# A change to a kernel

A Trainium2 kernel in raw Bass. Each change is traced through the code before it is run; then its result is given, and at the end why.

## The inputs

From the reference program:

~~~python
kernel_name = 'mk_sandwich_d1_jaxref_r8_31ab17'
~~~

The reference program's inputs, by name, type and shape:

~~~text
L0_attn_x: float32 [8, 256, 256]
L0_attn_w_qkv: float32 [3072, 256]
L0_attn_w_o: float32 [256, 2048]
L0_attn_qn_g: float32 [128]
L0_attn_qn_b: float32 [128]
L0_attn_kn_g: float32 [128]
L0_attn_kn_b: float32 [128]
L0_ffn_gate_w: float32 [8, 256]
L0_ffn_w_gate: float32 [8, 256, 176]
L0_ffn_w_up: float32 [8, 256, 176]
L0_ffn_w_down: float32 [8, 176, 256]
L0_ffn_shgate_w: float32 [256]
L0_ffn_shw_gate: float32 [256, 352]
L0_ffn_shw_up: float32 [256, 352]
L0_ffn_shw_down: float32 [352, 256]
~~~

## The kernel

This version passes the check below. Parts that the changes do not touch are left out, as marked.

~~~python
from contextlib import ExitStack
import concourse.bass as bass
from concourse import mybir
ALU = mybir.AluOpType
ACT = mybir.ActivationFunctionType
AXX = mybir.AxisListType.X
F32 = mybir.dt.float32
F32R = mybir.dt.float32r
NB = 8
S = 256
HID = 256
H = 16
HKV = 4
D = 128
NE = 8
# ... lines 16 to 21 left out
NG = NB * HKV
NU = 2 * NG
NHEAD = NB * H
# ... lines 25 to 27 left out
TOPK = 2
NTOK = NB * S
NLIST = NE * NTOK
NRT = (TOPK * NTOK - NE) // 128 + NE
NBEHIND = NRT - TOPK * NTOK // 128
NROW = NLIST + 128 * NBEHIND
RW = HID + 4
TOK2, SLOT1, WDIFF, WSEC = range(HID, RW)
NSH = 2 * HE
SHUP = 2 * NSH
NKT = 3
SWN = 2 * SHUP + NKT * HID
SWPART = [(0, SHUP), (SHUP, 2 * SHUP), (2 * SHUP, SWN)]
HA, HP = 128, 256
EA = 2 * NSH
EB = EA + HID
EH = EB + HID
ELO = EH
# ... lines 46 to 53 stand in the diff
ITEM.update({R0 + j: ("R", j) for j in range(NRT)})
# ... lines 55 to 72 stand in the diff
LATE = LS + 6
STEPS = NHEAD + LATE + 2
QFIRST = 6
MEAN = {(2, 0): 2, (2, 1): 3, (3, 0): 6, (3, 1): 7}
CENTRE = {(2, 0): 4, (2, 1): 4, (3, 0): 8, (3, 1): 8}
HI = {(2, 0): 4, (2, 1): 5, (3, 0): 8, (3, 1): 9}
LO = {(2, 0): 5, (2, 1): 6, (3, 0): 9, (3, 1): 10}
WOS = [5, 6, 7, 8, 9, 10, 11, 12]
ZERO = 16
SWHI = [120, 121, 131]
PARTS = [(0, 512, 0, 4), (512, 768, 4, 5)]
ROUNDS = [(0, 3), (3, 2)]
def is_head(s, lag):
    return 0 <= s - LS - lag < NHEAD
def span(t):
    return slice(128 * t, 128 * t + 128 * (t + 1))
def program(nc, x_d, wqkv_d, wo_d, gb_d, sw_d, ew_d, cs_d, const_d, route_d, spare_d, out_d):
    with ExitStack() as ctx:
# ... lines 91 to 96 left out
        def f(ap):
            return ap.bitcast(F32)
# ... lines 99 to 103 left out
        W = sb("W", [128, 32256], F32R)
# ... lines 105 to 138 left out
        pQ = pb("pQ", 1024)
# ... lines 140 to 142 left out
        pA = pb("pA", 512)
# ... lines 144 to 159 left out
        ew_raw = [part(ropes, z * EH, EH) for z in range(3)]
# ... lines 161 to 167 left out
        for c, (a, b) in enumerate(CHUNKS):
# ... lines 169 to 189 left out
        EAT = 2 * SWN
        ew = [part(W, EAT + x * EW, EW) for x in range(NE)]
# ... lines 192 to 198 left out
        ractb = [part(ropes, YRING * HID + i * HP, HP) for i in range(2)]
        yl = [part(stage, 0, 1024), part(stage, 1024, 1024), part(ropes, 0, 1024), part(ropes, 1024, 1024),
              part(ropes, 2048, 1024), part(ropes, 3648, 1024), part(stage, 2048, 1024), part(stage, 3072, 1024)]
        yl = [y.rearrange("p (t c) -> p t c", t=2) for y in yl]
        oh = sb("oh", [128, NT, NE], F32R)
        csum = sb("csum", [128, len(CHUNKS), NE], F32R)
        uptri = sb("uptri", [128, 128], F32R)
        one = sb("one", [128, 2], F32R)
        ones = one[:, 0:1].to_broadcast([128, 128])
        rw = sb("rw", [128, 2, 2, NR], F32R)
        slots = sb("slots", [128, TOPK, NT], mybir.dt.uint32)
        st2 = sb("st2", [128, 2, 6])
        mv2 = sb("mv2", [128, 4, 2, 2])
        lr2 = sb("lr2", [128, 4, 2])
        nb2 = sb("nb2", [128, 4, 2])
        pX2 = [pQ[:, 512 * z:512 * z + 256] for z in range(2)]
        pR = [pQ[:, 512 * z:512 * z + NSH] for z in range(2)]
# ... lines 216 to 222 stand in the diff
        pU = pS[0][:, 0:NSH]
        pAT = pP[:, 0:384]
        pD = pO[:, 0:256]
        pRT = pA[:, 0:256]
        pY = pS[1][:, 0:256]
        s_dx = [sem(f"s_dx{b}") for b in range(NB // 2 + 1)]
        s_dwq = [sem(f"s_dwq{i}") for i in range(5)]
        s_dconst, s_dtab = sem("s_dconst"), sem("s_dtab")
        s_dwo = [sem("s_dwo0"), sem("s_dwo1")]
        s_dsw, s_droute, s_zeroed = sem("s_dsw"), sem("s_droute"), sem("s_zeroed")
        s_dew = [sem(f"s_dew{z}") for z in range(2)]
        s_scat = sem("s_scat")
        s_dxg = [sem(f"s_dxg{z}") for z in range(4)]
        s_dys = [sem(f"s_dys{z}") for z in range(YRING)]
        s_dyl = [sem(f"s_dyl{p}") for p in range(NPAIR)]
        s_out = sem("s_out")
        s_ln1T, s_qkT, s_pT, s_ln2T, s_hU, s_xT, s_uT, s_rT = (
# ... lines 240 to 244 left out
        s_wmean_a, s_wqhi, s_spread, s_wohi, s_swhi, s_ewhi = (
            sem(n) for n in ("s_wmean_a", "s_wqhi", "s_spread", "s_wohi", "s_swhi", "s_ewhi"))
# ... lines 247 to 255 left out
        s_t2, s_v, s_qT, s_masked, s_max, s_rinv, s_PT, s_aT, s_wo = (
            sem(n) for n in ("s_t2", "s_v", "s_qT", "s_masked", "s_max", "s_rinv", "s_PT", "s_aT", "s_wo"))
# ... lines 258 to 260 left out
        s_ones, s_route, s_oh, s_csum, s_gap, s_chain, s_placed, s_slots, s_list = (
            sem(n) for n in ("s_ones", "s_route", "s_oh", "s_csum", "s_gap", "s_chain", "s_placed", "s_slots",
                             "s_list"))
        s_logit, s_ewlo_d, s_ewhalf, s_uact, s_ulo, s_xlo, s_ract, s_rlo = (
            sem(n) for n in ("s_logit", "s_ewlo_d", "s_ewhalf", "s_uact", "s_ulo", "s_xlo", "s_ract", "s_rlo"))
# ... lines 266 to 269 left out
        s_add, s_mul, s_rope, s_swlo, s_ewlo_p, s_shalf, s_zrow, s_weq, s_wsel, s_ysum = (
            sem(n) for n in ("s_add", "s_mul", "s_rope", "s_swlo", "s_ewlo_p", "s_shalf", "s_zrow", "s_weq",
# ... lines 272 to 278 left out
        def wait_ewlo(e, x):
            low_d = sorted(ELO_D.values())
            if x in low_d:
                e.wait_ge(s_ewlo_d, low_d.index(x) + 1)
            else:
                e.wait_ge(s_ewlo_p, [y for y in range(NE) if y not in low_d].index(x) + 1)
        def wait_place(e, x):
            if x < 3:
                e.wait_ge(s_qkv, 4 * NG)
            elif x < 7:
                e.wait_ge(s_oproj, (NHEAD - 12, NHEAD - 4, NHEAD, NHEAD)[x - 3])
            else:
                e.wait_ge(s_pv, NHEAD // 2)
# ... lines 292 to 297 left out
        def _(e):
# ... lines 299 to 321 left out
            for y in range(5):
                r = slice(y * NROW // 640, (y + 1) * NROW // 640)
# ... lines 324 to 328 left out
            def load_ew(x):
                if x >= 2:
                    e.wait_ge(s_dew[x % 2], 16 * (x // 2))
                if x < 3:
                    e.wait_ge(s_rope, NU)
                else:
                    wait_ewlo(e, x - 3)
                    e.wait_ge(s_ewhalf, x - 2)
                e.dma_start(ew_raw[x % 3], ew_d[:, x * EH:(x + 1) * EH]).then_inc(s_dew[x % 2], 16)
# ... lines 338 to 364 left out
        def _(e):
# ... lines 366 to 370 left out
            def ln1_T(b):
# ... lines 372 to 376 left out
                else:
                    e.wait_ge(s_aT, 8 * (b - 1))
                for kk in range(2):
                    for t in range(2):
                        p = e.transpose(pA[:, kk * 256 + t * 128:kk * 256 + t * 128 + 128],
                                        hrow[:, t, kk * 128:kk * 128 + 128], ident)
                p.then_inc(s_ln1T, 1)
            def qkv(u, y):
# ... lines 385 to 389 left out
                if u > 0 and y == 0:
                    e.wait_ge(s_t2, 2 * u - 1)
                if u > 0 and y == 1:
                    e.wait_ge(s_v, u)
                for kk in range(2):
# ... lines 395 to 398 left out
                    p = mm3(pQ[:, c0:c1], [hT[:, b % 2, i, kk, t * 128:t * 128 + 128] for i in range(2)],
# ... lines 400 to 432 left out
            def pv(i):
                G = i // 2
                out = pA[:, :].rearrange("p (j c) -> p j c", j=2)
                e.wait_ge(s_PT, 2 * i + 2)
                if i % 2 == 0:
                    e.wait_ge(s_v, 2 * G + 2)
                if i > 0:
                    e.wait_ge(s_aT, i)
# ... lines 441 to 446 left out
                if 2 * i + 13 == 119:
                    e.wait_ge(s_placed, 1)
# ... lines 449 to 451 left out
            def out_proj(n):
                b, h = divmod(n, H)
                if n % 2 == 0:
                    e.wait_ge(s_aT, n // 2 + 1)
                if b == 0:
                    e.wait_ge(s_wo, h // 2 + 1)
                elif h == 0:
                    e.wait_ge(s_osb, b)
                for t in range(2):
                    c = 256 * (n % 2) + 128 * t
                    p = mm3(pO[:, 256 * t:256 * t + 256], [aT[:, y, c:c + 128] for y in range(2)],
                            [WO[:, y, h, :] for y in range(2)], h == 0 and t == 0, t == 1)
                p.then_inc(s_oproj, 1)
            def ln2_T(b):
                e.wait_ge(s_h2row, 2 * b + 2)
                if b == NB - 2:
                    e.wait_ge(s_t2, 2 * NU)
# ... lines 469 to 474 stand in the diff
                                        rows[:, 2 * b + t, kk * 128:kk * 128 + 128], ident)
                p.then_inc(s_ln2T, 1)
            def logits(b):
                e.wait_ge(s_h2, b + 1)
                if b != NB - 2:
                    e.wait_ge(s_aT, min(15 + 8 * b, NHEAD // 2))
                if b == 0:
                    e.wait_ge(s_ones, 4)
                left = hT[:, (b + 1) % 2, :, :, :]
                for t in range(2):
                    for kk in range(2):
                        at = slice(t * 128, t * 128 + 128)
                        e.matmul(pL[b][:, t, :], left[:, 0, kk, at], rw[:, kk, :, :].rearrange("p i r -> p (i r)"),
                                 start=kk == 0, stop=False, skip_group_check=True)
                        p = e.matmul(pL[b][:, t, 0:NR], left[:, 1, kk, at], rw[:, kk, 0, :], start=False,
                                     stop=kk == 1, skip_group_check=True)
                p.then_inc(s_logits, 1)
            def u_rows(m):
# ... lines 493 to 499 stand in the diff
                    e.wait_ge(s_hUlo, m - 1)
                e.wait_ge(s_h2row, m + 1)
                for kk in range(2):
                    p = e.transpose(pX2[m % 2][:, kk * 128:kk * 128 + 128], rows[:, m, kk * 128:kk * 128 + 128], ident)
                p.then_inc(s_hU, 1)
            def u_gate(m):
                if m == 0:
                    e.wait_ge(s_swlo, len(SWHI))
                    e.wait_ge(s_qT, 2 * NU)
                elif m == UFIRST:
                    e.wait_ge(s_xlo, NRT)
                else:
                    e.wait_ge(s_usilu, m)
                e.wait_ge(s_hUlo, m + 1)
                for kk in range(2):
                    p = mm3(pG, [h2T[m][:, i, kk, :] for i in range(2)], [gate_w(i, kk) for i in range(2)], kk == 0,
                            kk == 1)
                p.then_inc(s_ugate, 1)
            def u_up(m):
                if m == 0:
                    e.wait_ge(s_max, NHEAD)
# ... lines 521 to 526 left out
            def u_T(m):
                e.wait_ge(s_uact, m + 1)
                if m == 0:
                    e.wait_ge(s_PT, NHEAD)
                else:
                    e.wait_ge(s_ulo, m)
                for k in range(NKT):
                    p = e.transpose(pAT[:, k * 128:k * 128 + 128], actb[m % 2][:, k * 128:k * 128 + 128], ident)
                p.then_inc(s_uT, 1)
            def u_down(m):
                e.wait_ge(s_ulo, m + 1)
                if m == 0:
                    e.wait_ge(s_osb, NB)
                else:
                    e.wait_ge(s_shared, m)
                for k in range(NKT):
                    p = mm3(pD, [aTs[m % 2][:, i, k * 128:k * 128 + 128] for i in range(2)],
                            [shdown_w(i, k) for i in range(2)], k == 0, k == NKT - 1)
                p.then_inc(s_udown, 1)
            def places(c):
                a, b = CHUNKS[c]
# ... lines 548 to 558 stand in the diff
                p = e.matmul(out, uptri[:, :], oh[:, a:b, :], start=True, stop=False,
                             skip_group_check=True)
                if c > 0:
                    p = e.matmul(out, ones,
                                 csum[:, c - 1:c, :].to_broadcast([128, b - a, NE]), start=False, stop=False,
                                 skip_group_check=True)
                for t in range(b - a - 1):
                    p = e.matmul(out[:, t + 1:b - a, :], ones,
                                 oh[:, a + t:a + t + 1, :].to_broadcast([128, b - a - 1 - t, NE]), start=False,
                                 stop=t == b - a - 2, skip_group_check=True)
                p.then_inc(s_pos, 1)
            def counts():
                e.wait_ge(s_csum, len(CHUNKS))
                e.matmul(pCnt, ones, csum[:, LASTC, :], start=True, stop=True, skip_group_check=True).then_inc(s_cnt, 1)
            place_of = {}
            def expert_place(j):
                place_of[j] = e.value_load(rlist[0:1, 1, j:j + 1], min_val=EAT, max_val=EAT + (NE - 1) * EW)
            def expert(j, at, n):
                return W[:, bass.ds(place_of[j], EW)][:, at:at + n]
            def x_T(j):
                e.wait_ge(s_dxg[j % 4], 16 * (j // 4 + 1))
                if j == 0:
                    e.wait_ge(s_usilu, UFIRST)
                else:
                    e.wait_ge(s_xlo, j)
                for kk in range(2):
                    p = e.transpose(pX[:, kk * 128:kk * 128 + 128], xg[j % XRING][:, kk * 128:kk * 128 + 128], ident)
                p.then_inc(s_xT, 1)
# ... lines 587 to 593 stand in the diff
                e.wait_ge(s_xlo, j + 1)
                if j < 2:
                    e.wait_ge(s_hUlo, UFIRST)
                else:
                    e.wait_ge(s_ract, j - 1)
                for kk in range(2):
                    p = mm3(pR[j % 2], [xT[j % 2][:, i, kk, :] for i in range(2)],
                            [expert(j, i * ELO + kk * NSH, NSH) for i in range(2)], kk == 0, kk == 1)
                p.then_inc(s_rup, 1)
                if j + 1 < NRT:
                    expert_place(j + 1)
            def r_T(j):
                e.wait_ge(s_ract, j + 1)
                if j == 0:
                    e.wait_ge(s_aT, NHEAD // 2)
                else:
                    e.wait_ge(s_rlo, j)
                for k in range(2):
                    p = e.transpose(pRT[:, k * 128:k * 128 + 128], ractb[j % 2][:, k * 128:k * 128 + 128], ident)
                p.then_inc(s_rT, 1)
            def r_down(j):
                e.wait_ge(s_rlo, j + 1)
                if j >= 1:
                    e.wait_ge(s_y, j)
                hi, lo = (aTr[j % 2][:, i, :] for i in range(2))
                mm3(pY, (hi[:, 0:128], lo[:, 0:128]), [expert(j, at, HID) for at in (EA, ELO + EA)], True, False)
                for i, a in enumerate((hi, lo)):
                    p = e.matmul(pY, a[:, 128:256], expert(j, EB, HID), start=False, stop=i == 1, skip_group_check=True)
                p.then_inc(s_rdown, 1)
            def ffn(q):
                kind, i = item(q)
                before, h = item(q - 1)
                before2, g = item(q - 2)
# ... lines 627 to 632 stand in the diff
                    u_rows(0)
                if kind == "U" and i == UFIRST:
                    u_rows(UFIRST)
                if kind != "R" and before == "R":
                    r_T(h)
                if kind == "U":
                    u_gate(i)
                if kind != "R" and before == "R":
                    r_down(h)
                if kind == "U" and after == "U":
                    u_rows(i + 1)
                if before2 == "U":
                    u_down(g)
                if before == "U":
# ... lines 647 to 656 stand in the diff
                    x_T(k)
                if kind == "R":
                    r_up(i)
                    if before == "R":
                        r_T(h)
                    if before2 == "R":
                        r_down(g)
            ln1_T(0)
            for s in range(STEPS):
                n = s - LS
                tu, tr = divmod(s - 5, 2)
                if s < QFIRST:
                    qkv(s // 2, s % 2)
                if 0 <= tu < NU:
                    qk_T(tu, tr)
                if is_head(s, 0):
                    scores(n)
                if QFIRST <= s < 2 * NU:
# ... lines 675 to 692 left out
                if s in COUNT and s < U0:
                    places(COUNT[s])
# ... lines 695 to 698 left out
        def _(e):
# ... lines 700 to 715 left out
            def ln1_hi(b):
# ... lines 717 to 721 left out
                e.activation(hT[:, b % 2, 0, :, :], pA[:, :].rearrange("p (k c) -> p k c", k=2),
                             ACT.Copy).then_inc(s_hThi, 1)
            def rope(u, y):
# ... lines 725 to 730 left out
                if y == 1:
                    e.activation(vh[:, G % 4, t, 0, :], pQ[:, QKW:GW], ACT.Copy)
                for h in range(h0, h1):
                    a = e.activation(t2[:, z, h * D:h * D + D], pQ[:, h * D:h * D + D], ACT.Square,
# ... lines 735 to 758 left out
            def pv_hi(i):
# ... lines 760 to 762 left out
                e.activation(aT[:, 0, :], pA[:, :], ACT.Copy).then_inc(s_aThi, 1)
# ... lines 764 to 777 left out
            def ew_hi(x):
                e.wait_ge(s_dew[x % 2], 16 * (x // 2 + 1))
                wait_place(e, x)
                e.activation(ew[x][:, 0:EH], ew_raw[x % 3][:, 0:EH], ACT.Copy).then_inc(s_ewhi, 1)
# ... lines 782 to 797 left out
            def u_rows_hi(m):
# ... lines 799 to 801 left out
                else:
                    e.wait_ge(s_score, NHEAD)
                e.activation(h2T[m][:, 0, :, :], pX2[m % 2].rearrange("p (k c) -> p k c", k=2),
                             ACT.Copy).then_inc(s_hUhi, 1)
            def choice(c):
                a, b = CHUNKS[c]
                e.wait_ge(s_gap, c + 1)
                e.activation(rows[:, a:b, WDIFF:WDIFF + 1].rearrange("p t c -> p (t c)"), gap[c], ACT.Tanh,
                             scale=0.5).then_inc(s_wdiff, 1)
# ... lines 811 to 814 left out
            def u_silu(m):
                e.wait_ge(s_ugate, m + 1)
                if m == UFIRST:
# ... lines 818 to 826 left out
            def u_out(m):
                e.wait_ge(s_udown, m + 1)
                if m == 0:
                    e.wait_ge(s_qkT, 2 * NU)
# ... lines 831 to 842 left out
            def r_silu(j):
# ... lines 844 to 846 left out
                else:
                    e.wait_ge(s_uact, UFIRST)
# ... lines 849 to 854 left out
            def r_out(j):
                e.wait_ge(s_rdown, j + 1)
                e.wait_ge(s_wsel, j // 4 + 1)
                if j >= YRING:
                    e.wait_ge(*ys_done(j - YRING))
                e.activation(yb[j % YRING], pY, ACT.Copy, scale=wsel[:, j % 16:j % 16 + 1]).then_inc(s_y, 1)
            def last_apply(p):
                e.wait_ge(s_nb2, NB + p // 2 + 1)
                for t in range(2):
                    a = e.activation(yl[p][:, t, 0:HID], yl[p][:, t, 0:HID], ACT.Identity, bias=nb2[:, p % 4, t:t + 1],
                                     scale=lr2[:, p % 4, t:t + 1])
                a.then_inc(s_fapp, 1)
            def ffn(q):
                kind, i = item(q)
                before, h = item(q - 1)
                before2, g = item(q - 2)
                after, k = item(q + 1)
# ... lines 872 to 879 stand in the diff
                    u_rows_hi(0)
                if kind != "R" and before == "R":
                    r_out(f3)
                    r_out(g)
                if kind == "U" and i == UFIRST:
                    u_rows_hi(i)
                if kind != "R" and before == "R":
                    r_hi(h)
                if kind == "U":
                    u_silu(i)
                if kind != "R" and before == "R":
                    r_out(h)
                if kind == "U" and after == "U":
                    u_rows_hi(i + 1)
                if before2 == "U":
                    u_out(g)
                if before == "U":
                    u_hi(h)
                if q == TLAST:
                    logit_lo(NB - 1)
                if after == "R":
                    x_hi(k)
                if kind == "R":
                    if before3 == "R":
                        r_out(f3)
# ... lines 905 to 911 stand in the diff
                if q in EHI:
                    ew_hi(EHI[q])
                if q - 1 in PAIR and PAIR[q - 1] % 2 == 1:
                    last_apply(PAIR[q - 1] - 1)
                    last_apply(PAIR[q - 1])
            wq_mean(0, 1)
            wq_hi(0, 0)
            wq_hi(0, 1)
            ln1_hi(0)
            wq_mean(1, 0)
            wq_mean(1, 1)
            spread(0, "A")
            spread(0, "C")
            for s in range(STEPS):
                n = s - LS
                tu, tr = divmod(s - 5, 2)
                if QFIRST <= s <= 2 * NU:
# ... lines 929 to 946 left out
                if 0 <= tu < NU:
# ... lines 948 to 980 left out
        def _(e):
# ... lines 982 to 990 left out
            def ln1_apply(b):
# ... lines 992 to 994 left out
                for t in range(2):
                    a = e.tensor_scalar(hrow[:, t, :], X[:, 2 * b + t, :], mv[:, t, 0:1], lr[:, t:t + 1], ALU.subtract,
                                        ALU.mult)
                a.then_inc(s_hrow, 1)
            def ln1_lo(b):
                e.wait_ge(s_hThi, b + 1)
                e.tensor_tensor(hT[:, b % 2, 1, :, :], pA[:, :].rearrange("p (k c) -> p k c", k=2),
                                f(hT[:, b % 2, 0, :, :]), ALU.subtract).then_inc(s_hT, 1)
# ... lines 1003 to 1009 left out
            def wq_centre(g, kk):
# ... lines 1011 to 1015 left out
                e.tensor_tensor(qk, qk, wmean[:, g, 5 * kk:5 * kk + 5].unsqueeze(2).to_broadcast([128, 5, D]),
                                ALU.subtract).then_inc(s_wcen, 1)
            def wq_lo(g, kk):
                e.wait_ge(s_wqhi, 2 * g + kk + 1)
                e.tensor_tensor(WQ[:, g, 1, kk, :], raw_q[g][:, kk, :], f(WQ[:, g, 0, kk, :]),
                                ALU.subtract).then_inc(s_wqlo_d, 1)
# ... lines 1022 to 1040 left out
            def rope(u, y):
# ... lines 1042 to 1047 left out
                e.tensor_tensor(t1[:, z3, h0 * D:h1 * D], pQ[:, h0 * D:h1 * D],
                                TA[:, t, h0:h1, :].rearrange("p h d -> p (h d)"), ALU.mult)
                src = pQ[:, h0 * D:h1 * D].rearrange("p (h s d) -> p h s d", s=2, d=64)
                dst = t2[:, z, h0 * D:h1 * D].rearrange("p (h s d) -> p h s d", s=2, d=64)
                tab = TC[:, t, h0:h1, :].rearrange("p h (s d) -> p h s d", s=2)
                e.tensor_tensor(dst, src[:, :, ::-1, :], tab, ALU.mult).then_inc(s_t2, 1)
                if y == 1:
                    e.tensor_tensor(vh[:, G % 4, t, 1, :], pQ[:, QKW:GW], f(vh[:, G % 4, t, 0, :]),
                                    ALU.subtract).then_inc(s_v, 1)
            def qT_lo(u, r):
# ... lines 1058 to 1061 left out
                e.tensor_tensor(dst[1], pT[:, 0:n * 128].rearrange("p (h c) -> p h c", h=n), f(dst[0]),
                                ALU.subtract).then_inc(s_qT, 1)
# ... lines 1064 to 1077 left out
            def probs_lo(n):
                e.wait_ge(s_PThi, n + 1)
                e.tensor_tensor(PT[:, 1, n % 2, :], pP[:, 0:384], f(PT[:, 0, n % 2, :]),
                                ALU.subtract).then_inc(s_PT, 1)
            def pv_lo(i):
                e.wait_ge(s_aThi, i + 1)
                e.tensor_tensor(aT[:, 1, :], pA[:, :], f(aT[:, 0, :]), ALU.subtract).then_inc(s_aT, 1)
            def wo_lo(i):
                e.wait_ge(s_wohi, i + 1)
                e.tensor_tensor(WO[:, 1, 2 * i:2 * i + 2, :], wo_raw[i], f(WO[:, 0, 2 * i:2 * i + 2, :]),
                                ALU.subtract).then_inc(s_wo, 1)
# ... lines 1089 to 1097 left out
            def out_scale(b):
                e.wait_ge(s_olr, b + 1)
                for t in range(2):
                    a = e.tensor_scalar(osb[:, t, :], osb[:, t, :], mv[:, 2 + t, 0:1], lr[:, 2 + t:3 + t], ALU.subtract,
                                        ALU.mult)
                a.then_inc(s_oscale, 1)
            def out_add(b):
                e.wait_ge(s_oscale, b + 1)
                e.tensor_tensor(X[:, 2 * b:2 * b + 2, :], X[:, 2 * b:2 * b + 2, :], osb[:, :, :], ALU.add).then_inc(s_res, 1)
            def router_constants():
                e.wait_ge(s_droute, 16)
                e.tensor_scalar(one[:, :], uptri_raw[:, 0:2], 0.0, 1.0, ALU.mult, ALU.add).then_inc(s_ones, 1)
                e.wait_ge(s_ones, 1)
                e.tensor_copy(uptri[:, :], uptri_raw).then_inc(s_ones, 1)
                e.tensor_copy(rw[:, :, 0, :], rw_raw).then_inc(s_ones, 1)
                e.wait_ge(s_ones, 3)
                e.tensor_tensor(rw[:, :, 1, :], rw_raw, f(rw[:, :, 0, :]), ALU.subtract).then_inc(s_ones, 1)
            def ew_lo(x):
# ... lines 1116 to 1126 stand in the diff
            def pads():
                e.wait_ge(s_swlo, len(SWHI))
                for z in range(2):
                    e.memset(actb[z][:, NSH:384], 0.0)
            def norm_aggr(k):
                e.wait_ge(s_bn2, k + 1)
                if 4 <= k < NB + 4:
                    e.wait_ge(s_nb2, k - 3)
                elif k >= 4:
                    e.wait_ge(s_nb2, NB + (k - NB - 4) // 2 + 1)
                for t in range(2):
                    a = e.bn_aggr(mv2[:, k % 4, t, :], st2[:, t, :])
                a.then_inc(s_aggr2, 1)
            def ln2_stats(b):
                e.wait_ge(s_res, b + 1)
                if b >= 1:
                    e.wait_ge(s_aggr2, b)
# ... lines 1144 to 1147 left out
            def ln2_lo(b):
                e.wait_ge(s_h2hi, b + 1)
                e.tensor_tensor(hT[:, (b + 1) % 2, 1, :, :], pB[b].rearrange("p (k c) -> p k c", k=2),
                                f(hT[:, (b + 1) % 2, 0, :, :]), ALU.subtract).then_inc(s_h2, 1)
# ... lines 1152 to 1155 left out
            def u_rows_lo(m):
                e.wait_ge(s_hUhi, m + 1)
                e.tensor_tensor(h2T[m][:, 1, :, :], pX2[m % 2].rearrange("p (k c) -> p k c", k=2),
                                f(h2T[m][:, 0, :, :]), ALU.subtract).then_inc(s_hUlo, 1)
# ... lines 1160 to 1165 left out
            def u_lo(m):
                e.wait_ge(s_uhi, m + 1)
                e.tensor_tensor(aTs[m % 2][:, 1, :], pAT, f(aTs[m % 2][:, 0, :]), ALU.subtract).then_inc(s_ulo, 1)
            def to_all(c, v):
                a, b = CHUNKS[c]
                return v.unsqueeze(2).to_broadcast([128, b - a, NE])
            def route_max(c, y):
                a, b = CHUNKS[c]
                src = (L[:, a:b, 0:NE], lw[c])[y]
                at = 9 * c + 5 * y
                if y == 0:
                    e.wait_ge(s_logit, b // 2)
                    if c == 1:
                        e.wait_ge(s_rope, NU)
                        e.wait_ge(s_qkT, 2 * NU)
# ... lines 1181 to 1187 left out
            def route_first(c, y):
                a, b = CHUNKS[c]
# ... lines 1190 to 1199 left out
            def route_next(c):
                a, b = CHUNKS[c]
# ... lines 1202 to 1204 left out
            def route_gap(c):
                a, b = CHUNKS[c]
                e.tensor_tensor(gap[c], m12[c][:, 0, :], m12[c][:, 1, :], ALU.subtract).then_inc(s_gap, 1)
                e.wait_ge(s_chain, 5 * c + 2)
                e.tensor_tensor(oh[:, a:b, :], oh12[c][:, 0, :, :], oh12[c][:, 1, :, :], ALU.add).then_inc(s_oh, 1)
            def route_count(c):
                a, b = CHUNKS[c]
# ... lines 1212 to 1228 left out
            def ends(c, col):
                a, b = CHUNKS[c]
                return rows[:, a:b, col:col + 1].rearrange("p t c -> p (t c)")
            def place_read(c):
                a, b = CHUNKS[c]
                e.wait_ge(s_pos, c + 1)
                if c == LASTC:
                    e.wait_ge(s_cnt, 1)
                e.tensor_tensor(place[c], pPos[c], ebase.unsqueeze(1).to_broadcast([128, b - a, NE]),
                                ALU.add).then_inc(s_placed, 1)
            def place_own(c):
                a, b = CHUNKS[c]
                e.wait_ge(s_placed, c + 1)
# ... lines 1242 to 1245 left out
            def place_ends(c):
                a, b = CHUNKS[c]
# ... lines 1248 to 1252 left out
            def tile_ends():
                k = 5 * len(CHUNKS)
# ... lines 1255 to 1262 left out
            def tile_list():
                k = 5 * len(CHUNKS)
                e.wait_ge(s_chain, k + 4)
                e.tensor_tensor(cum39, end8.unsqueeze(1).to_broadcast([128, NRT, NE]),
                                jrow.unsqueeze(2).to_broadcast([128, NRT, NE]), ALU.is_le).then_inc(s_chain, 1)
                e.wait_ge(s_chain, k + 5)
                e.tensor_reduce(ej, cum39, AXX, ALU.add).then_inc(s_chain, 1)
                e.wait_ge(s_chain, k + 6)
                e.tensor_scalar(wj, ej, float(NE - 1), float(EW), ALU.min, ALU.mult).then_inc(s_chain, 1)
                e.tensor_tensor(cum39, cum39, n8.unsqueeze(1).to_broadcast([128, NRT, NE]), ALU.mult).then_inc(s_chain, 1)
                e.wait_ge(s_chain, k + 8)
                e.tensor_scalar(rlist[:, 1, :], wj, float(EAT), None, ALU.add)
                e.tensor_reduce(bj, cum39, AXX, ALU.add).then_inc(s_chain, 1)
                e.wait_ge(s_chain, k + 9)
                e.scalar_tensor_tensor(bj, bj, -128.0, jrow, ALU.mult, ALU.add).then_inc(s_chain, 1)
                e.wait_ge(s_chain, k + 10)
                e.scalar_tensor_tensor(own, ej, float(NTOK), bj, ALU.mult, ALU.add).then_inc(s_chain, 1)
                e.wait_ge(s_chain, k + 11)
                e.tensor_copy(rlist[:, 0, :], own).then_inc(s_list, 1)
            def x_lo(j):
                e.wait_ge(s_xhi, j + 1)
                e.tensor_tensor(xT[j % 2][:, 1, :, :], pX.rearrange("p (k c) -> p k c", k=2),
                                f(xT[j % 2][:, 0, :, :]), ALU.subtract).then_inc(s_xlo, 1)
# ... lines 1286 to 1296 left out
            def r_lo(j):
                e.wait_ge(s_rhi, j + 1)
                e.tensor_tensor(aTr[j % 2][:, 1, :], pRT, f(aTr[j % 2][:, 0, :]), ALU.subtract).then_inc(s_rlo, 1)
# ... lines 1300 to 1313 left out
            def ffn(q):
# ... lines 1315 to 1319 left out
                if q == TLAST:
                    ln2_lo(NB - 1)
                if q == U0:
                    u_rows_lo(0)
                if kind == "U" and i == UFIRST:
# ... lines 1325 to 1331 left out
                if q == TLAST:
# ... lines 1333 to 1354 left out
                    route_max(0, 1)
                if q == 113:
                    route_first(0, 1)
                if q == 114:
                    route_hot(0, 1)
                if q == 115:
                    route_gap(0)
                if q == 116:
                    route_count(0)
                if q == 120:
                    place_own(0)
                if q == 122:
                    place_ends(0)
                if q == S6 + 10:
                    route_first_choice(1)
                if q == S6 + 11:
                    route_second_choice(1)
# ... lines 1372 to 1402 stand in the diff
                    last_add(PAIR[q - 2] - 1)
                    last_add(PAIR[q - 2])
            ln1_stats(0)
            wq_mean00()
            wq_centre(0, 0)
            ln1_apply(0)
            wq_centre(0, 1)
            ln1_lo(0)
            wq_lo(0, 1)
            table0("A")
            table0("C")
            wq_centre(1, 0)
            wq_centre(1, 1)
            table0("B")
            for s in range(STEPS):
                n = s - LS
                tu, tr = divmod(s - 5, 2)
# ... lines 1420 to 1440 left out
                if 0 <= tu < NU:
                    qT_lo(tu, tr)
                if QFIRST <= s <= 2 * NU:
# ... lines 1444 to 1474 left out
        def _(e):
# ... lines 1476 to 1482 left out
            def rope(u):
# ... lines 1484 to 1487 left out
                e.wait_ge(s_t2, 2 * u + 2)
# ... lines 1489 to 1504 left out
            def ln1_apply(b):
                e.wait_ge(s_lr, b + 1)
                e.wait_ge(s_ln1T, b)
                for t in range(2):
                    a = e.tensor_scalar(hrow[:, t, :], X[:, 2 * b + t, :], mv[:, t, 0:1], lr[:, t:t + 1], ALU.subtract,
                                        ALU.mult)
                a.then_inc(s_hrow, 1)
            def out_scale(b):
                e.wait_ge(s_olr, b + 1)
                for t in range(2):
                    a = e.tensor_scalar(osb[:, t, :], osb[:, t, :], mv[:, 2 + t, 0:1], lr[:, 2 + t:3 + t], ALU.subtract,
# ... lines 1516 to 1532 left out
            def last_root(g):
# ... lines 1534 to 1537 left out
                z = slice(2 * (g % 2), 2 * (g % 2) + 2)
# ... lines 1539 to 1541 left out
                e.wait_ge(s_var2, NB + g + 1)
                e.tensor_tensor(lr2[:, z, :], lr2[:, z, :], half[:, 0:4].rearrange("p (a b) -> p a b", a=2),
                                ALU.pow).then_inc(s_lr2, 1)
                e.wait_ge(s_lr2, NB + g + 1)
                e.tensor_tensor(nb2[:, z, :], nb2[:, z, :], lr2[:, z, :], ALU.mult).then_inc(s_nb2, 1)
            def row_tokens(a, b):
                return e.tensor_copy(rows[:, a:b, TOK2:TOK2 + 1].rearrange("p t c -> p (t c)"), tok2[:, a:b])
            def row_ends():
                e.wait_ge(s_wqlo_d, 7)
                e.wait_ge(s_wqlo_p, 1)
                e.wait_ge(s_droute, 16)
                row_tokens(0, 14)
                e.memset(zrow, 0.0).then_inc(s_zrow, 1)
            def sw_lo(i):
                e.wait_ge(s_swhi, i + 1)
                a, b = SWPART[i]
                e.tensor_tensor(sw[1][:, a:b], sw_raw[i], f(sw[0][:, a:b]), ALU.subtract).then_inc(s_swlo, 1)
            def ew_lo(x):
# ... lines 1560 to 1565 stand in the diff
                e.wait_ge(s_zeroed, 96)
                e.wait_ge(s_h2row, m + 1)
                e.indirect_dma_start(xs_d[:, :], bass.IndirectOffsetOnAxis(ap=slots[:, k, m:m + 1], axis=0),
                                     rows[:, m, :], None).then_inc(s_scat, 16)
            def scatter_all(c, a, b):
                for m in range(a, b):
                    for k in range(TOPK):
                        scatter(c, m, k)
            def r_select(g):
                a, b = 4 * g, min(4 * g + 4, NRT)
                n, z, y = b - a, a % XRING, a % 16
                def ends(col):
                    return xgs[:, z:z + n, col:col + 1].rearrange("p t c -> p (t c)")
                for j in range(a, b):
                    e.wait_ge(s_dxg[j % 4], 16 * (j // 4 + 1))
                    if j >= 16:
                        e.wait_ge(*ys_done(j - 16))
                e.tensor_tensor(weq[:, 0:n], ends(SLOT1), own[:, a:b], ALU.subtract).then_inc(s_weq, 1)
# ... lines 1584 to 1588 left out
                e.tensor_tensor(wsel[:, y:y + n], weq[:, 4:4 + n], ends(WSEC), ALU.add)
                e.tensor_tensor(weq[:, 0:n], weq[:, 0:n], ends(TOK2), ALU.add).then_inc(s_weq, 1)
                e.wait_ge(s_weq, 4 * g + 4)
                e.tensor_copy(dst[:, y:y + n], weq[:, 0:n]).then_inc(s_wsel, 1)
            def r_out(j):
                e.wait_ge(s_y, j + 1)
                e.indirect_dma_start(ys_d[:, :], bass.IndirectOffsetOnAxis(ap=dst[:, j % 16:j % 16 + 1], axis=0),
                                     yb[j % YRING], None).then_inc(s_dys[j % YRING], 16)
            def last_ysum(p):
                e.wait_ge(s_dyl[p], 16)
                e.tensor_tensor(yl[p][:, :, 0:HID], yl[p][:, :, 0:HID], yl[p][:, :, HID:2 * HID],
                                ALU.add).then_inc(s_ysum, 1)
            def ffn(q):
                kind, i = item(q)
                before3, f3 = item(q - 3)
                if q == 129:
                    scatter_all(0, 0, 2)
                    ln2_root(NB - 2)
# ... lines 1607 to 1625 stand in the diff
                    r_out(f3)
                if q == U1:
                    r_out(NRT - 3)
                    r_out(NRT - 2)
                    r_out(NRT - 1)
                if kind == "R" and i % 4 == 3 and i + 1 < NRT:
                    r_select((i + 1) // 4)
                if q + 1 in PAIR:
                    last_ysum(PAIR[q + 1])
                if q in PAIR and PAIR[q] % 2 == 1:
                    last_root(PAIR[q] // 2)
            e.memset(half[:, :], -0.5).then_inc(s_half, 1)
            e.wait_ge(s_half, 1)
            ln1_root(0)
            e.wait_ge(s_dtab, 32)
            e.tensor_scalar(gb[:, 2:4, :], gb[:, 2:4, :], float(D) ** -0.5, None, ALU.mult).then_inc(s_gain, 1)
            e.wait_ge(s_wqhi, 1)
            e.tensor_tensor(WQ[:, 0, 1, 0, :], raw_q[0][:, 0, :], f(WQ[:, 0, 0, 0, :]),
                            ALU.subtract).then_inc(s_wqlo_p, 1)
# ... lines 1645 to 1651 left out
            for s in range(STEPS):
                if 0 < s < QFIRST and (s - 1) % 2 == 1:
                    rope((s - 1) // 2)
                if QFIRST <= s <= 2 * NU and (s - 1) % 2 == 1:
# ... lines 1656 to 1676 left out
def kernel(**inputs):
# ... lines 1678 to 1714 left out
    for at in (0, 64):
        down[at:at + HE - HA, :, 1] = a["ffn_w_down"][:, HA:].transpose(1, 0, 2)
    ew = np.concatenate([up, down.reshape(128, NE, 2 * HID)], axis=2).reshape(128, NE * EH)
# ... lines 1718 to 1728 left out
    arrays = {
        "x": x, "wqkv": wqkv, "wo": wo, "gb": gb, "sw": sw, "ew": ew, "cs": cs,
# ... lines 1731 to 1740 left out
~~~

## The check

Each version is built for the chip and then run in the instruction-level simulator with its race detector on. The run must end, and the outputs must be finite and agree with the reference within bounds. A version can fail by a data race, a semaphore race, a deadlock, NaN or inf, wrong values, a read of memory that it has not written, or a refusal by the build. The simulator fills memory that was never written with NaN and refuses most reads of bytes that still belong to an earlier tile.

## Change 1, to the kernel above

~~~diff
--- before.py
+++ after.py
@@ -46,8 +46,8 @@
 EW = EH + EB
 XRING = 8
 YRING = 4
-U0 = 142
-UFIRST = 10
+U0 = 139
+UFIRST = 11
 R0 = U0 + UFIRST
 U1 = R0 + NRT
 ITEM = {U0 + m: ("U", m) for m in range(UFIRST)}
@@ -55,18 +55,17 @@
 ITEM.update({U1 + m - UFIRST: ("U", m) for m in range(UFIRST, NT)})
 CHUNKS = [(0, 10), (10, 14), (14, 16)]
 LASTC = len(CHUNKS) - 1
-TLAST = U0 + 3
-COUNT = {118: 0, 138: 1, TLAST + 2: 2}
-PLACE = {119: 0, 139: 1, TLAST + 2: 2}
+TLAST = U0 + 5
+COUNT = {118: 0, 142: 1, TLAST + 1: 2}
+PLACE = {119: 0, 142: 1, TLAST + 1: 2}
 COUNT_PV = [(s - 12) // 2 for s in COUNT]
 S6 = 125
 CHUNK_OF = {m: c for c, (a, b) in enumerate(CHUNKS) for m in range(a, b)}
 NPAIR = NT // 2
 PAIR = {U1 + 3 + p: p for p in range(NPAIR)}
 SEND = U1 + 3 + NPAIR + 4
-EHI = {133: 0, 136: 1, 140: 2, 142: 3, 143: 4, 145: 5, 146: 6, 148: 7}
-ELO_D = {141: 2, 143: 3, 144: 4, 148: 5}
-EHALF = {134: 0, 137: 1, 141: 2, 143: 3, 144: 4, 147: 5, 148: 6, 149: 7}
+EHI = {133: 0, 136: 1, 138: 2, 140: 3, 142: 4, 144: 5, 146: 6, 147: 7}
+ELO_D = {147: 5, 148: 6, 149: 7}
 def item(q):
     return ITEM.get(q, ("", 0))
 LS = 8
@@ -216,7 +215,7 @@
         pB = [pA[:, 0:512]] * (NB - 2) + [pQ[:, 0:512], pA[:, 0:512]]
         pL = [p[:, 0:4 * NR].rearrange("p (t r) -> p t r", t=2) for p in pB]
         pPos = [p[:, 0:8 * (b - a)].rearrange("p (t e) -> p t e", t=b - a)
-                for p, (a, b) in zip((pA, pQ[:, 512:1024], pA), CHUNKS)]
+                for (a, b) in CHUNKS for p in (pA,)]
         pCnt = pA[:, 480:488]
         pG = pT[:, 0:NSH]
         pX = pT[:, 0:256]
@@ -469,6 +468,8 @@
                     e.wait_ge(s_v, NU)
                 else:
                     e.wait_ge(s_aT, min(14 + 8 * b, NHEAD // 2))
+                if b == NB - 1:
+                    e.wait_ge(s_placed, 2)
                 for kk in range(2):
                     for t in range(2):
                         p = e.transpose(pB[b][:, kk * 256 + t * 128:kk * 256 + t * 128 + 128],
@@ -493,7 +494,8 @@
                 if m == 0:
                     e.wait_ge(s_logit, NB - 1)
                 elif m == 1:
-                    e.wait_ge(s_placed, 2)
+                    e.wait_ge(s_t2, 2 * NU)
+                    e.wait_ge(s_v, NU)
                 elif m == UFIRST:
                     e.wait_ge(s_ract, NRT)
                 else:
@@ -548,11 +550,7 @@
                 e.wait_ge(s_oh, c + 1)
                 if c > 0:
                     e.wait_ge(s_csum, c)
-                if c == 1:
-                    e.wait_ge(s_t2, 2 * NU)
-                    e.wait_ge(s_v, NU)
-                else:
-                    e.wait_ge(s_aT, min(COUNT_PV[c], NHEAD // 2))
+                e.wait_ge(s_aT, min(COUNT_PV[c], NHEAD // 2))
                 if c == LASTC:
                     e.wait_ge(s_logit, NB)
                 out = pPos[c]
@@ -587,7 +585,7 @@
             def r_up(j):
                 if j == 0:
                     e.wait_ge(s_list, 1)
-                    for x in (5, 7):
+                    for x in (4, 7):
                         wait_ewlo(e, x)
                     e.wait_ge(s_ewhalf, NE)
                     expert_place(0)
@@ -627,6 +625,8 @@
                 after, k = item(q + 1)
                 if q == TLAST:
                     ln2_T(NB - 1)
+                if q in COUNT and COUNT[q] == 1:
+                    places(1)
                 if kind != "R" and before2 == "R" and before == "R":
                     r_down(g)
                 if q == U0 - 1:
@@ -647,10 +647,9 @@
                     u_T(h)
                 if q == TLAST:
                     logits(NB - 1)
-                if q in COUNT and q >= U0:
-                    places(COUNT[q])
-                    if COUNT[q] == LASTC:
-                        counts()
+                if q in COUNT and COUNT[q] == LASTC:
+                    places(LASTC)
+                    counts()
                 if kind == "U":
                     u_up(i)
                 if after == "R":
@@ -872,8 +871,10 @@
                 before3, f3 = item(q - 3)
                 if q == TLAST - 1:
                     ln2_apply(NB - 1)
-                if q == U0 - 3:
+                if q == 137:
                     shared_gate(0, 14)
+                if q == TLAST + 1:
+                    choice(LASTC)
                 if q == TLAST:
                     ln2_hi(NB - 1)
                 if q == U0:
@@ -905,7 +906,7 @@
                     r_silu(i)
                     if before == "R":
                         r_hi(h)
-                if q in PLACE:
+                if q in PLACE and PLACE[q] < LASTC:
                     choice(PLACE[q])
                 if q == TLAST + 2:
                     shared_gate(14, NT)
@@ -1116,11 +1117,6 @@
                 e.wait_ge(s_ewhi, x + 1)
                 e.tensor_tensor(ew[x][:, ELO:EW], ew_raw[x % 3][:, 0:EB], f(ew[x][:, 0:EB]),
                                 ALU.subtract).then_inc(s_ewlo_d, 1)
-            def ew_half(x):
-                b = slice(EB, EH)
-                e.wait_ge(s_ewhi, x + 1)
-                e.tensor_tensor(ew[x][64:128, b], ew_raw[x % 3][64:128, b], f(ew[x][64:128, b]),
-                                ALU.subtract).then_inc(s_ewhalf, 1)
             def shared_half(k, a, b):
                 e.wait_ge(s_sgate, k + 1)
                 e.tensor_scalar(sgate[:, a:b], sgate[:, a:b], 0.5, 0.5, ALU.mult, ALU.add).then_inc(s_shalf, 1)
@@ -1372,31 +1368,29 @@
                 if q == S6 + 12:
                     route_gap(1)
                     route_count(1)
-                if q == 139:
+                if q == 138:
+                    shared_half(0, 0, 14)
+                    pads()
+                if q == 142:
                     place_read(1)
                     place_own(1)
                     place_ends(1)
-                if q == U0 - 2:
-                    shared_half(0, 0, 14)
-                if q == TLAST + 1:
+                if q == TLAST:
                     route_first_choice(2)
                     route_second_choice(2)
                     route_gap(2)
                     route_count(2)
-                if q == TLAST + 2:
+                if q == TLAST + 1:
                     place_read(2)
                     place_own(2)
                     place_ends(2)
                     tile_ends()
+                if q == TLAST + 2:
+                    tile_list()
                 if q == TLAST + 3:
-                    tile_list()
                     shared_half(1, 14, NT)
                 if q in ELO_D:
                     ew_lo(ELO_D[q])
-                if q in EHALF:
-                    ew_half(EHALF[q])
-                if q == U0 - 1:
-                    pads()
                 if q in PAIR:
                     last_sum(PAIR[q])
                 if q - 2 in PAIR and PAIR[q - 2] % 2 == 1:
@@ -1560,6 +1554,14 @@
                 e.wait_ge(s_ewhi, x + 1)
                 e.tensor_tensor(ew[x][:, ELO:EW], ew_raw[x % 3][:, 0:EB], f(ew[x][:, 0:EB]),
                                 ALU.subtract).then_inc(s_ewlo_p, 1)
+            def ew_half(x):
+                b = slice(EB, EH)
+                e.wait_ge(s_ewhi, x + 1)
+                if x not in ELO_D.values():
+                    e.wait_ge(s_ewlo_p, x + 1)
+                e.tensor_tensor(ew[x][64:128, b], ew_raw[x % 3][64:128, b], f(ew[x][64:128, b]),
+                                ALU.subtract).then_inc(s_ewhalf, 1)
+                e.wait_ge(s_ewhalf, x + 1)
             def scatter(c, m, k):
                 e.wait_ge(s_slots, c + 1)
                 e.wait_ge(s_zrow, 1 if c < LASTC else 2)
@@ -1607,19 +1609,27 @@
                     scatter_all(0, 2, 6)
                     sw_lo(2)
                     ew_lo(0)
+                    ew_half(0)
                     scatter_all(0, 6, 8)
                     row_tokens(14, 16).then_inc(s_zrow, 1)
                     ew_lo(1)
-                if q == U0 - 1:
+                    ew_half(1)
+                    scatter_all(0, 8, 10)
+                    ew_lo(2)
+                    ew_half(2)
+                if q == 142:
                     out_root(NB - 1)
-                    scatter_all(0, 8, 9)
+                    ew_lo(3)
+                    ew_half(3)
                     ln2_root(NB - 1)
-                    scatter_all(0, 9, 10)
+                    ew_lo(4)
+                    ew_half(4)
                     scatter_all(1, 10, 14)
-                    ew_lo(6)
-                if q == TLAST + 2:
+                if q == TLAST + 1:
                     scatter_all(2, 14, 16)
-                    ew_lo(7)
+                    ew_half(5)
+                    ew_half(6)
+                    ew_half(7)
                 if kind == "R" and i == 0:
                     r_select(0)
                 if kind == "R" and before3 == "R":
~~~

### Trace

1. The hunks in order.
- Constants: U0 142→139, UFIRST 10→11, TLAST 145→144, COUNT {118,142,145}, PLACE {119,142,145}, and EHI, ELO_D and EHALF.
- pPos: chunk 1 moves from pQ's second bank to pA.
- ln2_T(7) gains s_placed ≥ 2. u_rows(1) swaps s_placed for s_t2 and s_v.
- places(1) waits on s_aT.
- r_up(0) checks ew 4 and 7.
- PE ffn: places(1) goes first at 142, places(2) and counts at 145.
- ACT: shared_gate at 137, choice(2) early in 145.
- DVE: ew_half is removed, pads and shared_half go to 138, and route/place/tile_list move.
- Pool: gains ew_half, ew_lo(2..4) and ew_half(5..7), with scatters reordered.

2. Numbers. NRT = 4088//128 + 8 = 39. R0 = 139+11 = 150 (was 152), U1 = 189. U items 0..10 run at q = 139..149, R at 150..188, and U 11..15 at 189..193. STEPS = 128+14+2 = 144, so the U items now overlap steps 139..143. COUNT_PV = [53, 65, 66]; min with 64 gives 53, 64, 64.

3. Can places(1) in pA overwrite live data? The last `pv` is i = 63 at step 2·63+13 = 139, and `e.wait_ge(s_aT, 64)` follows both readers of pA (pv_hi, then pv_lo). Older logits in pA, b ≤ 5, are behind s_oh ≥ 2, since route_max(1) waits s_logit ≥ 7. Closed.

4. Who may overwrite pPos[1]? The next pA writer is ln2_T(7) at 144, with `e.wait_ge(s_placed, 2)`. place_read(1) on DVE at 142 waits s_pos ≥ 2, which PE produces at the head of ffn(142), before any PE wait on s_placed 2. No cycle there.

5. Chunk 2: places(2) at 145 waits s_oh 3, s_csum 2, s_aT 64 and s_logit 8. logits(7) runs at 144, and waits s_h2, so ln2_lo(7) has read pB[7]. counts() writes pA columns 480..487 with start=True. That clears bits in the bank but not data, as the Trainium skill's PSUM page states, and nothing accumulates into pPos[2] afterwards. place_read(2) waits s_cnt, so there is no read against the PE write. r_T(0) reuses pA after r_up(0), which waits s_list, behind tile_list at 146 and hence place_read(2). Safe.

6. pQ: u_rows(0) uses bank one after s_logit 7. u_rows(1) uses bank two and waits s_t2 128 and s_v 64, the final counts of the rope reads. Later rows wait s_hUlo m−1, which is the two-deep rule. With UFIRST odd, u_rows(11) uses pX2[1] after s_ract 39, so both pR banks are free. r_up(0) and r_up(1) wait s_hUlo 11. Parity does no harm.

7. Semaphore counts for expert weights. low_d = [5,6,7], so Pool increments s_ewlo_p for 0..4. In ew_half, `s_ewlo_p, x + 1` for x = 0..4 asks 1..5: exact. r_up checks 4 (Pool's 5) and 7 (DVE's 3), the last of each. s_ewhalf reaches 8 from one engine, and each increment is waited for before the next. No mixed producers.

8. Is ew_half legal on Pool? It reads and writes SBUF only, all operands at partition 64. It overwrites columns EB:EH of rows 64..127 in place. ew_lo reads only 0:EB of ew and raw and writes ELO:EW, with ELO = EH. Disjoint, so for x = 5..7 DVE and Pool may run in any order. Both follow s_ewhi.

9. Raw buffer reuse: load_ew(x) waits ew_lo(x−3) and s_ewhalf x−2.
- x=3: ew_lo(0) and half 1, both Pool 129.
- x=5: ew_lo(2), half 3, Pool 129.
- x=7: ew_lo(4), half 5, Pool 142.

ew_hi(3) on ACT is at 140, ew_hi(4) at 142, ew_hi(5) at 144, ew_hi(6) at 146 and ew_hi(7) at 147. Every producer lies in an earlier Pool batch. Closed by `wait_ewlo(e, x - 3)` together with the wait on s_ewhalf x−2.

10. Could Pool's queue form a cycle? At 129 it now waits until ACT 138 (ew_lo(2)), where it waited to ACT 136 before. Pool work for steps 130..137 is left out, but the batch work printed is ln2_root(6) before it and out_root(7) after it. At 142: out_root(7), ew_lo(3) (ACT 140), ln2_root(7), ew_lo(4) (ACT end of 142), then scatters on s_slots 2 (DVE 142). ACT's ln2_apply(7) at 143 needs ln2_root(7), already ahead of ew_lo(4). At 145, scatters need s_slots 3 from DVE 145, and ew_half(7) needs ACT 147; through 147 ACT and DVE do not need Pool's 145 batch on printed lines.

11. choice(2) on ACT at the start of 145 waits s_gap 3, which comes from DVE's route_gap(2) at 144. That needs s_logit 8 from DVE 144, which follows logits(7) at PE 144 and logit_lo at ACT 144, all earlier. PE's places(2) needs s_oh 3 and counts needs s_csum 3, both DVE 144. The chunk order on s_chain stays route(1), place(1), route(2), place(2), tile_ends, tile_list. No cycle.

12. Early U items against attention. u_gate(0) waits s_qT 128, u_up(0) s_max 128, u_T(0) at 140 s_PT 128; all belong to heads scored by step 135. u_down(0) is now at 141 and waits `s_osb, NB`. This needs out_proj(127), which needs pv(63) at 139. LATE = 14 suggests step 141. ACT's u_out(0) at 141 waits s_udown 1. If the last osb copy on ACT stood after ffn(141), this would be a hang; those loop lines are left out. The printed `elif h == 0: e.wait_ge(s_osb, b)` shows the copy must come promptly after the last head of a batch, but its exact step cannot be settled.

13. Likewise ln2_apply(7) at ACT 143 must find DVE's ln2_stats(7) ahead of DVE's waits on ACT 143. Those steps are left out too. pads at 138 waits s_swlo 3 (Pool 129, ACT 131), fine for sw_raw; any other tenant of actb is not shown. shared_half at 138 follows shared_gate at 137 through s_sgate.

14. Scatter data: scatter_all(0,8,10) waits s_h2row up to 10 and s_zrow 1. Rows 14 and 15 wait s_zrow 2, incremented at 129. The u tail: PAIR starts at U1+3, and pair 7 at 199 follows u_down(15) at 195. Values are kept.

15. Weighing. No printed line gives a race, a wrong count or an illegal operand. The residual risk is a hang from the tighter overlap at steps 141..143, resting on unseen lines. The riskiest new access is pPos[1] in pA, closed by s_aT 64 ahead and s_placed 2 behind. The forecast is a pass.

Verdict before the run: it passes the check (chance of passing: 72 in 100).

### Result

The version failed with a data race.

~~~text
RaceCondition: Serialization hazard (Pool instruction with Q7 core 4 reading SBUF partitions 64-79 then Pool instruction with Q7 core 0 reading SBUF partitions 64-79): the earlier instruction completes at semaphore $119 >= 192 and engine Pool has only waited for $119 >= 0 when the current instruction issues; two Q7 cores both reading, or both writing, the same 16 SBUF partitions at the same time can corrupt data and hang the Pool engine (seen on trn2 hardware). Make the Pool engine wait for the earlier instruction's completion before it issues the current one.
Earlier instruction:
I-15636 :  PL DMACopy out=[dt.float32@xs_set:[[260, 17280], [1, 260]]] in=[dt.float32@stage_set+1300:[[6144, 128], [1, 260]], dt.uint32@slots_set+21:[[32, 128], [1, 1]], R[Pool_last_index_15634]] queue=qPoolDynamic mode=Copy oob_is_err=True cce_op=AluOpType.bypass single_packet=False ant_dge_precooked=False  update:S[s_scat]+=16
Current instruction:
I-15643 :  PL TensorTensor wait:S[s_ewlo_p]>=1 out=[dt.float32r@W_set+2069696:[[32256, 64], [1, 256]]] in=[dt.float32@ropes_set+451520:[[7040, 64], [1, 256]], dt.float32@W_set+2069696:[[32256, 64], [1, 256]]] op=AluOpType.subtract  update:S[s_ewhalf]++1
~~~

## Trying a fix

The message pairs the Pool scatter of I-15636, which reads `rows[:, 5, :]` (stage offset 1300 = 5·260), with `ew_half(0)` of I-15643. The scatter completes at `s_scat` 192, twelve scatters of 16, as `scatter_all(0, 0, 2)` and `scatter_all(0, 2, 6)` issue; Pool waited for 0. Core 4 serves partitions 64-79 in the full-height scatter, while core 0 serves them in an operand starting at 64. `ew_half` waits for `s_ewhi` and `s_ewlo_p` only, and `ew_lo(0)` completing says nothing of a DMA. Moving `ew_half` to Pool set this off. Each `ew_half` must wait for all scatters issued before it, for 6, 8, 10, 10, 10, 16, 16 and 16 rows at two scatters a row. Waiting inside `ew_half` mends all eight places and keeps the move.

~~~diff
--- before.py
+++ after.py
@@ -1558,4 +1558,5 @@
                 b = slice(EB, EH)
                 e.wait_ge(s_ewhi, x + 1)
+                e.wait_ge(s_scat, 16 * TOPK * (6, 8, 10, 10, 10, NT, NT, NT)[x])
                 if x not in ELO_D.values():
                     e.wait_ge(s_ewlo_p, x + 1)
~~~

The counts become 192, 256, 320, 320, 320, 512, 512, 512, each exactly what Pool has issued by then, so every scatter is complete and no wait asks for a later one. The closing wait on `s_ewhalf` already protects the instructions behind. The scatters need nothing that comes after them on Pool, so no new cycle arises. What remains is a fault hidden behind this one, likely in the left-out attention tail at steps 139 to 143. A pass is more likely than not. Chance of passing: 66 in 100.

The patched version passed the check.

The run confirms that waiting for `s_scat` ends the reported hazard; the patched version was not run on a chip. The patch cures it. "Each `ew_half` must wait" is too broad: for x = 3, 4, 6 and 7 the earlier `ew_half` has already waited for the same count. Waits before calls 0, 1, 2 and 5 would do. Pool gives up running its expert halves beside scatters in flight.

## Why change 1 failed

The rule comes from the message: two Q7 cores must not both read, or both write, the same 16 partitions at once, even in different buffers. The cores count from the operand's start partition. Before the change `ew_half` ran on the Vector engine, so its operands starting at partition 64 never met a Pool scatter. A chip is exposed too: the message records that the hazard can corrupt data and hang the Pool engine, as seen on trn2.

The trace in hindsight. Step 8 left the gap, though its sentences on bytes hold. It wrote "SBUF only, all operands at partition 64" and rested on "Disjoint", comparing columns only. It treated Pool instructions as bound to each other only through shared bytes, and did not ask which core serves partition 64.

The added lines gave the clue: `ew_half` waits for `s_ewlo_p` before its work and for `s_ewhalf` after it. Listing its Pool neighbours at 129 shows `scatter_all(0, 2, 6)` ahead, ending in `.then_inc(s_scat, 16)` with no Pool wait for it. Step 7 checked the counts of the waits, but not which earlier Pool instructions they leave out. Steps 10 and 14 listed the scatters only for cycles and for row data. Step 15 then wrote "No printed line gives a race", which is false: the scatter, `ew_half(0)` and the wait between them are all printed.

`ew_half(5)`, directly after `scatter_all(2, 14, 16)` and with no `s_ewlo_p` wait in that branch, has the same gap by the code. The patched version fences it as well, but no run tested that place alone. The pass also shows that the hang feared in steps 12 and 13 does not occur in the patched version.

To carry over. When an instruction moves to Pool and its operands start at another partition than those of the Pool work around it, map each Q7 core from the operand's start partition. Then check that Pool has waited for the completion of every earlier Pool instruction, indirect DMAs included, in which another core reads the same 16 partitions that this one reads, or writes the same 16 that this one writes, even in a different buffer.
